# A change to a kernel

A Trainium2 kernel in raw Bass for eight cores. Each change is traced through the code before it is run; then its result is given, and at the end why.

## The inputs

From the reference program:

~~~python
kernel_name = 'mk_sandwich_d1_jaxref_r8_8caa69'
~~~

The reference program's inputs, by name, type and shape, before any split over the cores:

~~~text
L0_attn_x: float32 [16, 256, 128]
L0_attn_fw_in_w: float32 [512, 128]
L0_attn_fw_conv_w: float32 [256, 1, 4]
L0_attn_fw_conv_b: float32 [256]
L0_attn_fw_xproj_w: float32 [40, 256]
L0_attn_fw_dt_w: float32 [256, 8]
L0_attn_fw_dt_b: float32 [256]
L0_attn_fw_Alog: float32 [256, 16]
L0_attn_fw_Dp: float32 [256]
L0_attn_fw_out_w: float32 [128, 256]
L0_attn_bw_in_w: float32 [512, 128]
L0_attn_bw_conv_w: float32 [256, 1, 4]
L0_attn_bw_conv_b: float32 [256]
L0_attn_bw_xproj_w: float32 [40, 256]
L0_attn_bw_dt_w: float32 [256, 8]
L0_attn_bw_dt_b: float32 [256]
L0_attn_bw_Alog: float32 [256, 16]
L0_attn_bw_Dp: float32 [256]
L0_attn_bw_out_w: float32 [128, 256]
L0_attn_proj_w: float32 [128, 256]
L0_attn_proj_b: float32 [128]
L0_attn_ln_w: float32 [128]
L0_attn_ln_b: float32 [128]
L0_ffn_w1_w: float32 [512, 128]
L0_ffn_w1_s: float32 [512]
L0_ffn_w2_w: float32 [512, 128]
L0_ffn_w2_s: float32 [512]
L0_ffn_h1_w: float32 [512, 512]
L0_ffn_h1_s: float32 [512]
L0_ffn_h2_w: float32 [512, 512]
L0_ffn_h2_s: float32 [512]
L0_ffn_w3_w: float32 [128, 512]
L0_ffn_w3_s: float32 [128]
~~~

## The kernel

This version passes the check below. Parts that the changes do not touch are left out, as marked.

~~~python
import concourse.bass as bass
from concourse import mybir
from contextlib import ExitStack
CORES = 8
ALL_SEQS, L, C = 16, 256, 128
SEQS = ALL_SEQS // CORES
DI, NS, RANK, TAPS = 256, 16, 8, 4
HID = 512
NT = L // 128
DT = DI // 128
NQ = 2 * DT
NJ, DW = 4, 32
NK = NS // NJ
NR = 128 // DW
HL = L // 2
HT = HID // 128
EPS = 1e-5
SMALL = 2.0 ** -7
LEAST_A = 1e-18
FAR = 1e21
NDA = 3
NDB = 2
NEAR = 4
NG = 4
GT = L // NG
NREP = 2
NW = 3
TABLES = {"exp": 6, "silu": 18, "gelu": 10}
WARM = 4
WARM_UP = 10
NTAIL = 5
GROUPS = (((0,), (1,), (2, 3)), ((0, 1), (2, 3)))
def steps(text):
    return text.split()
ACT_RSTD = ("f0", "b0")
TILES = [(0, q, 0, L) for q in range(NQ)] + [(SEQS - 1, q, 0, HL) for q in range(DT)] \
    + [(SEQS - 1, q, 0, L) for q in range(DT, NQ)] + [(SEQS - 1, q, HL, HL) for q in range(DT)]
ALL_UNITS = NR * len(TILES)
ON_DVE = (ALL_UNITS - 2, ALL_UNITS - 1)
BACKS = ((0, (0, 1)), (1, (0,)), (1, (1,)))
ORDER = {
# ... lines 42 to 84 left out
    "pool": steps("f1:rstd p12 prod0 prod1 f0:du2 f0:mark2 prod2 prod3 prod4 prod5 prod6 prod7 prod8 prod9 prod10 "
# ... lines 86 to 88 left out
                   "b1:rstd_d b2:rstd_d"),
    "sp": steps("c00 cl00 ffn0 ffn1 ffn2 dstore01 rep1 ffn3 ffn4 dstore02 c01 rep2 cl01 affine rep3 c10 ffn5 ffn6 ffn7 "
                 "dstore10 rep4 c11 rep5 cl10 dstore12 cl11 ffn8 ffn9 rep6 rep7 rep8 rep9 out0 out1 out2"),
}
PE_ORDER = ORDER["pe"]
WARM = 5
STREAMS = ("f0", "f1", "b0", "b1", "b2")
def stream(step):
    if step[2:3] == ":":
        return step[:2]
    return "setup" if step in ("a_exp", "a_neg", "p12", "d_diag", "we", "fold", "w3", "taps", "tap_cols") else "scan"
def value(engine, step):
    mine = [s for s in ORDER[engine] if stream(s) == stream(step)]
    return mine.index(step) + 1
SHARED = [steps(r) for r in (
    "f0:in2 f0:in3", "f0:z0 f0:z1", "f0:z2 f0:z3", "f0:dt2 f0:dt3", "f1:in0 f1:in1", "f1:in2 f1:in3",
    "f1:z0 f1:z1", "f1:z2 f1:z3", "f1:dt0 f1:dt1", "f1:dt2 f1:dt3")] \
    + [[f"b0:{n}{m}", f"b0:{n}{m + 1}"] for n in ("a", "b", "h1_", "h2_") for m in range(0, HT, 2)] \
    + [[f"b1:{n}{m}" for m in range(HT)] for n in ("a", "b", "h1_", "h2_")]
def rounds_of(order):
    found = []
    for step in order:
        if not any(step in r for r in found):
            together = next((r for r in SHARED if step in r), [step])
            found.append(sorted(together, key=PE_ORDER.index))
    return found
BANK_ROUNDS = rounds_of([s.replace("early", "combine") for s in PE_ORDER
                         if s == "b2:early" or stream(s) not in ("setup", "scan", "b2")])
TAIL_ROUNDS = rounds_of([s for s in PE_ORDER if stream(s) == "b2" and s not in ("b2:early", "b2:combine")])
def bank_round(step):
    for rounds, banks in ((BANK_ROUNDS, NW), (TAIL_ROUNDS, NTAIL)):
        for i, r in enumerate(rounds):
            if step in r:
                return rounds, banks, i, r.index(step)
def filled(step):
    rounds, _, i, _ = bank_round(step)
    return rounds[i][-1]
def readers(step):
    s, name = step.split(":")
    n = name[-1]
    kind = name[:-1]
    if name[:4] == "warm":
        return []
    if name == "xT":
        return [("act", step)]
    if name == "combine":
        return [("act", f"{s}:x1")]
    if name == "w3":
        return [("dve", f"{s}:norm_d")]
    if kind == "dt":
        group = [g for g in GROUPS[int(s[1])] if int(n) in g][0]
        return [("dve", f"{s}:delta{group[0]}")]
    return {"in": [("dve", f"{s}:conv{n}")], "z": [("act", f"{s}:silu_z{n}")], "xd": [("act", f"{s}:xd{n}")],
            "bt": [("dve", f"{s}:diag{n}")],
            "dut": [("act", step)], "a": [("act", f"{s}:silu{n}")],
            "b": [("dve", f"{s}:mul{n}")], "h1_": [("act", f"{s}:gelu1_{n}")], "h2_": [("act", f"{s}:gelu2_{n}")]}[kind]
def unit(u):
    s, q, l, n = TILES[u // NR]
    return s, q, q // DT, u % NR, l, n
def on_pool(u):
    return u not in ON_DVE
def products_before(u, pool):
    return sum(on_pool(v) == pool for v in range(u))
def goes_on(u):
    return unit(u)[5] < L and unit(u)[4] == 0
def first_of(s, d):
    return min(u for u in range(ALL_UNITS) if unit(u)[0] == s and unit(u)[2] == d)
def build(nc, x, w, out):
    f32 = mybir.dt.float32
    ALU, ACT, AX = mybir.AluOpType, mybir.ActivationFunctionType, mybir.AxisListType
    c_dram = nc.dram_tensor("c_rows", (SEQS, 2, NS, L), f32).ap()
    delta_dram = nc.dram_tensor("delta_rows", (SEQS, NQ, DW, NR, L), f32).ap()
    x_seq = x.rearrange("s (h p) c -> s p h c", p=128)
    out_seq = out.rearrange("s (h p) c -> s p h c", p=128)
    with ExitStack() as ctx:
        def sb(name, shape, dtype=f32):
            return ctx.enter_context(nc.sbuf_tensor(name, shape, dtype))
        def sem(name):
            return ctx.enter_context(nc.semaphore(name))
        REP = sb("delta_rep", [128, NREP, NR, L])
        CR = sb("c_rep", [128, SEQS, 2, NK, L])
        DA = sb("decays", [128, NDA, NK * L])
        DG = sb("b_on_diagonals", [128, 2, NG, NS // 2, GT])
        DUT = sb("du_t", [128, NQ, NG, 128])
        PR = sb("prod", [128, 2, NR, NK, L])
        AR = sb("a_rep", [128, 2 * DT * NR, NK])
        HS = sb("state_between_stretches", [128, DT * NR, NK])
        XNT = sb("xn_t", [128, SEQS, L])
        U = sb("u", [128, SEQS, NQ, L])
        SZ = sb("silu_z", [128, SEQS, NQ, L])
        XD = sb("x_dbl", [128, SEQS, 2, L])
        RELU, EX, LN = (sb(n, [128, NQ, L]) for n in ("dt_relu", "exp_abs", "ln_exp"))
        big = sb("exp_is_large", [128, NQ, L], mybir.dt.uint8)
        DEL, DU = sb("delta", [128, SEQS, NQ, L]), sb("du", [128, NQ, L])
        X2T = sb("x2_t", [128, SEQS, L])
        first_ffn = sb("ffn_of_sequence_0", [128, 2, HT, L])
        second_ffn = sb("ffn_of_sequence_1", [128, 2, HT, L])
        XT, X1 = sb("x_tok", [128, SEQS, NT, C]), sb("x1", [128, SEQS, NT, C])
        TA = sb("normed", [128, SEQS, NT, C])
        ST, MV = sb("stats", [128, SEQS, 5, NT, 6]), sb("mean_var", [128, SEQS, 5, NT, 2])
        VE, RS = (sb(n, [128, SEQS, 5, NT]) for n in ("var_eps", "rstd"))
        ident, fold = sb("ident", [128, 128]), sb("fold", [128, DW])
        pick = sb("pick_channels_of_unit", [128, NEAR, NJ, DW])
        zeros = sb("zeros", [128, 128])
        eyes = sb("two_small_idents", [128, GT])
        mhalf, root, msmall = sb("minus_half", [128, NT]), sb("minus_root", [128, 1]), sb("minus_small", [128, 1])
        eps = sb("eps", [128, 1])
        lnw, lnb, pb, w3row = (sb(n, [128, C]) for n in ("lnw", "lnb", "proj_b_rows", "w3_s_rows"))
        n_in = sb("in_t", [128, 2, DI])
        tap_rows, tap_cols = sb("tap_rows", [2 * TAPS, DI]), sb("tap_columns", [128, DT, 2, TAPS])
        zT = sb("z_t", [128, NQ, 128])
        xpT = sb("xproj_t", [128, NQ, 128])
        dtT = sb("dt_t", [128, NQ, 128])
        P12, WE, DD = sb("proj_sum_t", [128, 128]), sb("w_eff", [128, NQ, C]), sb("d_diag", [128, NQ, 128])
        w1T, w2T = sb("w1_t", [128, HID]), sb("w2_t", [128, HID])
        h1T, h2T = sb("h1_t", [128, HT, HID]), sb("h2_t", [128, HT, HID])
        w3T = sb("w3_t", [128, HT, C])
        cols = sb("columns", [128, 3 * NQ + 4 * HT])
        cb, db, dp = (cols[:, NQ * i:NQ * (i + 1)] for i in range(3))
        s1c, s2c, h1c, h2c = (cols[:, 3 * NQ + HT * i:3 * NQ + HT * (i + 1)] for i in range(4))
        n_out = PR[:, 1, 1, 0:2, :].rearrange("p a (b c) -> p (a b) c", c=128)
        PT = PR[:, 1, 2, 0, :].rearrange("p (d c) -> p d c", d=2)
        FA, FG = ([v[:, i, :, :] for v in (first_ffn, second_ffn)] for i in range(2))
        over = FA[0]
        DB = [ctx.enter_context(nc.psum_tensor(f"dbu{i}", [128, NK, L], f32)) for i in range(NDB)]
        Y = ctx.enter_context(nc.psum_tensor("y", [128, 2, L], f32))
        BANKS = [ctx.enter_context(nc.psum_tensor(f"bank{i}", [128, 2, L], f32)) for i in range(NW)]
        TAIL_BANKS = [DB[i][:, 2 * h:2 * (h + 1), :] for h in (1, 0) for i in range(NDB)] + [Y]
        def psum(step):
            rounds, banks, i, place = bank_round(step)
            bank = (BANKS if rounds is BANK_ROUNDS else TAIL_BANKS)[i % banks]
            n = 2 * L if "rep_d" in step or "dut" in step else columns(step).stop - columns(step).start
            return bank[:, :, :].rearrange("p a l -> p (a l)")[:, n * place:n * (place + 1)]
        def squares(st, q):
            bank = bank_round(f"{st}:dt{q.start}")
            at = L * min(bank_round(f"{st}:dt{i}")[3] for i in range(q.start, q.stop))
            return BANKS[bank[2] % NW][:, :, :].rearrange("p a l -> p (a l)")[:, at:at + L * (q.stop - q.start)] \
                .rearrange("p (q l) -> p q l", l=L)
        def columns(step):
            if step[0] == "f":
                return slice(0, L)
            t = BACKS[int(step[1])][1]
            return slice(128 * t[0], 128 * (t[-1] + 1))
        def moments_of(step):
            ts = range(NT) if step[0] == "f" else BACKS[int(step[1])][1]
            return 0 if step[0] == "f" else 1 + "abcd".index(step[-1]), slice(ts[0], ts[-1] + 1)
        def aggregated(step):
            return step.replace("lvar", "aggr").replace("rstd", "aggr")
        def tokens(v):
            return v.rearrange("p (t c) -> p t c", c=C)
        def part(v, n):
            return v.rearrange("p k l -> p (k l)")[:, 0:NK * n].rearrange("p (k l) -> p k l", l=n)
        def decays(u):
            return DA[:, u % NDA, 0:NK * unit(u)[5]]
        def dbu(u):
            n = unit(u)[5]
            return flat(DB[u % NDB])[:, NK // 2 * (L - n):NK // 2 * (L + n)]
        def state(u):
            return part(PR[:, u // NR % 2, u % NR, :, :], unit(u)[5])
        def flat(v):
            return v[:, :, :].rearrange("p k l -> p (k l)")
        x_in = [sem(f"x_in{s}") for s in range(SEQS)]
        w_alog, w_cols, w_taps, w_in = sem("w_alog"), sem("w_cols"), sem("w_taps"), [sem("w_in0"), sem("w_in1")]
        padded, w_z = sem("padded"), sem("w_z")
        w_front, w_comb, w_w3, w_affine, w_ffn = (sem(n) for n in ("w_front", "w_comb", "w_w3", "w_affine", "w_ffn"))
        const_ok, zeros_ok, picked, eps_ok = sem("const_ok"), sem("zeros_ok"), sem("picked"), sem("eps_ok")
        TAKEN = {(e, k): sem(f"{e}_{k}") for e in ("pe", "act", "dve", "pool") for k in STREAMS + ("setup",)}
        dA_ready, dbu_ready = sem("dA_ready"), sem("dbu_ready")
        scan_done, prod_ready, state_kept = sem("scan_done"), sem("prod_ready"), sem("state_kept")
        pool_prod_ready = sem("pool_prod_ready")
        sums_done, gated = sem("sums_done"), sem("gated")
        rep_in = [sem(f"rep_in{i}") for i in range(NREP)]
        delta_out = [{g[0]: sem(f"delta_out{s}_{g[0]}") for g in GROUPS[s]} for s in range(SEQS)]
        c_out = [[sem(f"c_out{s}_{d}") for d in range(2)] for s in range(SEQS)]
        c_in = [[sem(f"c_in{s}_{d}") for d in range(2)] for s in range(SEQS)]
        out_done = sem("out_done")
        conv_part = sem("conv_part")
        def done(eng, engine, *steps_):
            eng.wait_ge(TAKEN[engine, stream(steps_[0])], max(value(engine, s) for s in steps_))
        def rep_ready(eng, u):
            n = u // NR
            if u < NEAR:
                done(eng, "pe", f"f0:rep_delta{u // 2}")
            elif u % NR == 0:
                eng.wait_ge(rep_in[n % NREP], 16 * NJ * ((n + 1) // NREP))
        def counts(engine, step):
            return TAKEN[engine, stream(step)]
        block = ctx.enter_context(nc.Block())
        @block.sync
        def _(sp):
            def load(dst, src, s_):
                sp.dma_start(dst, src).then_inc(s_, 16)
            def c_store(s, d):
                done(sp, "act", f"f{s}:xd{d}")
                sp.dma_start(c_dram[s, d], XD[RANK + NS:RANK + 2 * NS, s, d, :]).then_inc(c_out[s][d], 16)
            def c_load(s, d):
                sp.wait_ge(c_out[s][d], 16)
                for j in range(NJ):
                    rows = c_dram[s, d].rearrange("(m j) l -> j m l", j=NJ)[j:j + 1]
                    sp.dma_start(CR[DW * j:DW * (j + 1), s, d, :, :],
                                 rows.to_broadcast([DW, NK, L])).then_inc(c_in[s][d], 16)
            def delta_store(s, g):
                group = [t for t in GROUPS[s] if t[0] == g][0]
                q = slice(g, group[-1] + 1)
                done(sp, "dve" if s == 0 and g < DT else "pool", f"f{s}:mark{g}")
                for r in range(NR):
                    sp.dma_start(delta_dram[s, q, :, r].rearrange("q p l -> p q l"),
                                 DEL[DW * r:DW * (r + 1), s, q, :]).then_inc(delta_out[s][g], 16)
            def rep_load(n):
                s, q, _, _ = TILES[n]
                group = [g for g in GROUPS[s] if q in g][0]
                sp.wait_ge(delta_out[s][group[0]], 16 * NR)
                if n >= NREP:
                    sp.wait_ge(dA_ready, (n - NREP + 1) * NR)
                for j in range(NJ):
                    sp.dma_start(REP[DW * j:DW * (j + 1), n % NREP, :, :],
                                 delta_dram[s, q]) \
                        .then_inc(rep_in[n % NREP], 16)
            def ffn_load(i):
                if i:
                    sp.wait_ge(w_ffn, 16 * i)
                if i < 2:
                    load((w1T, w2T)[i][:, :], w[("w1_t", "w2_t")[i]], w_ffn)
                else:
                    k = (i - 2) % HT
                    load((h1T, h2T)[(i - 2) // HT][:, k, :], w[("h1_t", "h2_t")[(i - 2) // HT]][:, k, :], w_ffn)
            load(XT[:, 0, :, :], x_seq[0], x_in[0])
            load(n_in[:, 0, :], w["in_t"][:, 0, 0:DI], w_in[0])
            load(tap_rows[:, :], w["taps"].rearrange("a d (k c) -> (a d k) c", k=TAPS), w_taps)
            load(cols[:, :], w["columns"], w_cols)
            sp.wait_ge(padded, 2)
            load(xpT[:, :, 0:RANK + 2 * NS], w["xproj_t"], w_front)
            load(dtT[0:RANK, :, :], w["dt_t"], w_front)
            load(AR[:, :, :], w["a_log"], w_alog)
            load(n_in[:, 1, :], w["in_t"][:, 1, 0:DI], w_in[1])
            load(XT[:, 1, :, :], x_seq[1], x_in[1])
            load(zT[:, :, :].rearrange("p (d t) c -> p d (t c)", d=2), w["in_t"][:, :, DI:2 * DI], w_z)
            load(n_out, w["out_w"], w_comb)
            load(PT, w["proj_t"], w_comb)
            load(w3row[:, :], w["w3_s"].to_broadcast([128, C]), w_w3)
            load(w3T[:, :, :], w["w3_t"], w_w3)
            def out_store(b):
                s, ts = BACKS[b]
                done(sp, "dve", f"b{b}:res_d")
                t = slice(ts[0], ts[-1] + 1)
                sp.dma_start(out_seq[s][:, t, :], X1[:, s, t, :]).then_inc(out_done, 16)
            def take(step):
                if step == "affine":
                    load(lnw[:, :], w["ln_w"].to_broadcast([128, C]), w_affine)
                    load(lnb[:, :], w["ln_b"].to_broadcast([128, C]), w_affine)
                    load(pb[:, :], w["proj_b"].to_broadcast([128, C]), w_affine)
                elif step[:3] == "ffn":
                    ffn_load(int(step[3:]))
                elif step[:3] == "rep":
                    rep_load(int(step[3:]))
                elif step[:3] == "out":
                    out_store(int(step[3:]))
                else:
                    {"c": c_store, "cl": c_load, "dstore": delta_store}[step[:-2]](int(step[-2]), int(step[-1]))
            for step in ORDER["sp"]:
                take(step)
            sp.wait_ge(out_done, 16 * len(BACKS))
        @block.gpsimd
        def _(pool):
            def rstd(step):
                s = int(step[1]) if step[0] == "f" else BACKS[int(step[1])][0]
                n, t = moments_of(step)
                done(pool, "dve", step.replace("rstd", "var"))
                nc.gpsimd.tensor_tensor(RS[:, s, n, t], VE[:, s, n, t], mhalf[:, t], ALU.pow).then_inc(counts("pool", step), 1)
            def du(step):
                s, g = int(step[1]), [g for g in GROUPS[int(step[1])] if g[0] == int(step[-1])][0]
                q = slice(g[0], g[-1] + 1)
                done(pool, "dve", f"f{s}:delta{g[0]}")
                if s:
                    done(pool, "pe", *(f"f0:dut{i}" for i in g))
                nc.gpsimd.tensor_tensor(DU[:, q, :], DEL[:, s, q, :], U[:, s, q, :],
                                        ALU.mult).then_inc(counts("pool", step), 1)
            def mark(step):
                s, g = int(step[1]), [g for g in GROUPS[int(step[1])] if g[0] == int(step[-1])][0]
                first = 0 if g[0] < DT else L - 1
                done(pool, "pool", f"f{s}:du{g[0]}")
                nc.gpsimd.memset(DEL[:, s, g[0]:g[-1] + 1, first:first + 1], FAR).then_inc(counts("pool", step), 1)
            def sum_of_projections(step):
                pool.wait_ge(w_comb, 32)
                nc.gpsimd.tensor_tensor(P12[:, :], PT[:, 0, :], PT[:, 1, :], ALU.add).then_inc(counts("pool", step), 1)
            def scale_w3(step):
                pool.wait_ge(w_w3, 32)
                nc.gpsimd.tensor_tensor(w3T[:, :, :], w3T[:, :, :],
                                        w3row[:, :].rearrange("p (a c) -> p a c", a=1).to_broadcast([128, HT, C]),
                                        ALU.mult).then_inc(counts("pool", step), 1)
            def take(step):
                if step[:4] == "prod":
                    return product(int(step[4:]))
                name = step if step == "p12" else step.split(":")[-1].split("_")[0].rstrip("0123456789")
                {"rstd": rstd, "du": du, "mark": mark, "w": scale_w3, "p12": sum_of_projections}[name](step)
            def product(u):
                s, q, d, r, l, n = unit(u)
                if u == first_of(s, d):
                    pool.wait_ge(c_in[s][d], 16 * NJ)
                pool.wait_ge(scan_done, u + 1)
                if goes_on(u):
                    nc.gpsimd.tensor_copy(HS[:, NR * q + r, :], state(u)[:, :, n - 1]).then_inc(state_kept, 1)
                    pool.wait_ge(state_kept, sum(goes_on(v) for v in range(u + 1)))
                nc.gpsimd.tensor_tensor(state(u), state(u), CR[:, s, d, :, l:l + n], ALU.mult).then_inc(pool_prod_ready, 1)
            nc.gpsimd.memset(eps[:, :], EPS).then_inc(eps_ok, 1)
            nc.gpsimd.memset(mhalf[:, :], -0.5).then_inc(const_ok, 1)
            nc.gpsimd.memset(ident[:, :], 0.0).then_inc(const_ok, 1)
            pool.wait_ge(const_ok, 2)
            nc.gpsimd.affine_select(out=ident[:, :], in_=ident[:, :], compare_op=ALU.not_equal, fill=1.0,
                                    base=0, pattern=[[-1, 128]], channel_multiplier=1).then_inc(const_ok, 1)
            nc.gpsimd.memset(xpT[:, :, :], 0.0).then_inc(padded, 1)
            nc.gpsimd.memset(dtT[:, :, :], 0.0).then_inc(padded, 1)
            pool.wait_ge(const_ok, 3)
            for r in range(NEAR):
                i_ = nc.gpsimd.tensor_copy(pick[:, r, :, :], ident[:, DW * r:DW * (r + 1)]
                                           .rearrange("p (a d) -> p a d", a=1).to_broadcast([128, NJ, DW]))
            i_.then_inc(picked, 1)
            nc.gpsimd.tensor_tensor(eyes[:, :], ident[:, 0:GT], ident[:, GT:128], ALU.add).then_inc(picked, 1)
            nc.gpsimd.memset(root[:, :], -(3.0 ** 0.5) / 4)
            pool.wait_ge(picked, 2)
            nc.gpsimd.memset(msmall[:, :], -SMALL).then_inc(const_ok, 1)
            for step in ORDER["pool"]:
                take(step)
        @block.scalar
        def _(act):
            act_fn = nc.scalar.activation
            def load_tables(of):
                nc.scalar.add_instruction(mybir.InstLoadActFuncSet(
                    act_func_set_id=TABLES[of], name=nc.get_next_instruction_name(), engine=nc.scalar.engine, ins=[], outs=[]))
            def group(s, n):
                g = [g for g in GROUPS[s] if g[0] == n][0]
                return slice(g[0], g[-1] + 1)
            def made(step):
                done(act, "pe", filled(step))
            def take(step):
                if step[:6] == "tables":
                    return load_tables(step.split("_")[1])
                if step[:5] == "decay":
                    return decay(int(step[5:]))
                sem_ = counts("act", step)
                if step == "a_exp":
                    act.wait_ge(w_alog, 16)
                    act_fn(AR[:, :, :], AR[:, :, :], ACT.Exp).then_inc(sem_, 1)
                    return
                st, name = step.split(":")
                s = int(st[1]) if st[0] == "f" else BACKS[int(st[1])][0]
                n = int(name[-1]) if name[-1].isdigit() else None
                kind = name[:-1]
                if name[:4] in ("lvar", "rstd"):
                    i, t = moments_of(step)
                    if name[:4] == "lvar":
                        done(act, "dve", aggregated(step))
                        act.wait_ge(eps_ok, 1)
                        act_fn(VE[:, s, i, t], MV[:, s, i, t, 1], ACT.Ln, bias=eps[:, 0:1]).then_inc(sem_, 1)
                    else:
                        done(act, "act", step.replace("rstd", "lvar"))
                        act_fn(RS[:, s, i, t], VE[:, s, i, t], ACT.Exp, scale=-0.5).then_inc(sem_, 1)
                elif name == "x1":
                    done(act, "dve", f"{st}:norm_c")
                    t = BACKS[int(st[1])][1]
                    act_fn(X1[:, s, t[0]:t[-1] + 1, :], tokens(psum(f"{st}:combine")), ACT.Copy).then_inc(sem_, 1)
                elif st[0] == "f" and name == "xT":
                    made(step)
                    act_fn(XNT[:, s, :], psum(step), ACT.Copy).then_inc(sem_, 1)
                elif kind == "silu_u":
                    done(act, "dve", f"{st}:conv{n}")
                    act.wait_ge(w_cols, 16)
                    act_fn(U[:, s, n, :], U[:, s, n, :], ACT.Silu, bias=cb[:, n:n + 1]).then_inc(sem_, 1)
                elif kind == "silu_z":
                    made(f"{st}:z{n}")
                    act_fn(SZ[:, s, n, :], psum(f"{st}:z{n}"), ACT.Silu).then_inc(sem_, 1)
# ... lines 460 to 509 left out
            def decay(u):
                s, q, d, r, l, n = unit(u)
                done(act, "dve", "a_neg")
                rep_ready(act, u)
                if u >= NDA:
                    act.wait_ge(scan_done, u - NDA + 1)
                delta_ = psum(f"f0:rep_delta{u // 2}")[:, L * (u % 2):L * (u % 2 + 1)] if u < NEAR else REP[:, u // NR % NREP, r, l:l + n]
                for k in range(NK):
                    i_ = act_fn(decays(u)[:, n * k:n * (k + 1)], delta_,
                                ACT.Exp, scale=AR[:, NR * q + r, k:k + 1])
                i_.then_inc(dA_ready, 1)
# ... lines 521 to 524 left out
        def _(dve):
            def norm_of(step):
                st, name = step.split(":")
                b, n = int(st[1]), name[-1]
                if st[0] == "f":
                    return b, 0, [(t, XT[:, b, t, :]) for t in range(NT)], None
                s, ts = BACKS[b]
                if n in "ad":
                    made = f"{st}:combine" if n == "a" else f"{st}:w3"
                    return s, 1 + "abcd".index(n), [(t, tokens(psum(made))[:, i, :]) for i, t in enumerate(ts)], ("pe", made)
                made = ("dve", f"{st}:affine" if n == "b" else f"{st}:res_b")
                return s, 1 + "abcd".index(n), [(t, tokens(psum(f"{st}:combine"))[:, i, :]) for i, t in enumerate(ts)], made
            def stats(step):
                s, n, tiles, made = norm_of(step)
                if made:
                    done(dve, *made)
                else:
                    dve.wait_ge(x_in[s], 16)
                for t, src in tiles:
                    i_ = nc.vector.bn_stats(ST[:, s, n, t, :], src)
                i_.then_inc(counts("dve", step), 1)
            def aggr(step):
                s, n, tiles, _ = norm_of(step)
                done(dve, "dve", step.replace("aggr", "stats"))
                for t, _ in tiles:
                    i_ = nc.vector.bn_aggr(MV[:, s, n, t, :], ST[:, s, n, t, :])
                i_.then_inc(counts("dve", step), 1)
            def var(step):
                s, n, tiles, _ = norm_of(step)
                t = slice(tiles[0][0], tiles[-1][0] + 1)
                done(dve, "dve", step.replace("var", "aggr"))
                nc.vector.tensor_scalar(VE[:, s, n, t], MV[:, s, n, t, 1], EPS, None, ALU.add).then_inc(counts("dve", step), 1)
            def norm(step):
                s, n, tiles, _ = norm_of(step)
                done(dve, "act" if step[:2] in ACT_RSTD else "pool", step.replace("norm", "rstd"))
                for t, src in tiles:
                    i_ = nc.vector.tensor_scalar(TA[:, s, t, :], src, MV[:, s, n, t, 0:1], RS[:, s, n, t:t + 1],
                                                 ALU.subtract, ALU.mult)
                i_.then_inc(counts("dve", step), 1)
            def centre(step):
                s, n, tiles, _ = norm_of(step[:3] + "norm_a")
                dve.wait_ge(w_affine, 48)
                done(dve, "dve", step[:3] + "aggr_a")
                for t, src in tiles:
                    i_ = nc.vector.scalar_tensor_tensor(src, src, MV[:, s, n, t, 0:1], lnw[:, :],
                                                        ALU.subtract, ALU.mult)
                i_.then_inc(counts("dve", step), 1)
            def affine(step):
                s, n, tiles, _ = norm_of(step[:3] + "norm_a")
                done(dve, "dve", step[:3] + "centre")
                done(dve, "act" if step[:2] in ACT_RSTD else "pool", step[:3] + "rstd_a")
                for t, src in tiles:
                    i_ = nc.vector.scalar_tensor_tensor(src, src, RS[:, s, n, t:t + 1], lnb[:, :],
                                                        ALU.mult, ALU.add)
                i_.then_inc(counts("dve", step), 1)
            def residual(step):
                s, ts = BACKS[int(step[1])]
                t = slice(ts[0], ts[-1] + 1)
                done(dve, "dve", step.replace("res", "norm"))
                if step[-1] == "b":
                    to, other = tokens(psum(step[:3] + "combine")), XT
                else:
                    done(dve, "act", step[:3] + "x1")
                    to, other = X1[:, s, t, :], X1
                nc.vector.tensor_tensor(to, TA[:, s, t, :], other[:, s, t, :], ALU.add).then_inc(counts("dve", step), 1)
# ... lines 590 to 635 left out
            def diagonals(step):
                st, s, n = step[:2], int(step[1]), int(step[-1])
                done(dve, "pe", f"{st}:bt{n}")
                dve.wait_ge(picked, 2)
                if s:
                    dve.wait_ge(dbu_ready, NR * DT * (n + 1))
                by = [128, NG * NS // 2, GT]
                nc.vector.tensor_tensor(DG[:, n, :, :, :].rearrange("p g m t -> p (g m) t"),
                                        eyes[:, :].rearrange("p (a t) -> p a t", a=1).to_broadcast(by),
                                        psum(f"{st}:bt{n}")[:, 0:NG * NS // 2].rearrange("p (m a) -> p m a", a=1).to_broadcast(by),
                                        ALU.mult).then_inc(counts("dve", step), 1)
            def multiply(step):
                st, m = step[:2], int(step[-1])
                done(dve, "pe", filled(f"{st}:b{m}"))
                done(dve, "act", f"{st}:silu{m}")
                h_ = FA[BACKS[int(st[1])][0]][:, m, columns(step)]
                nc.vector.scalar_tensor_tensor(h_, psum(f"{st}:b{m}"), s2c[:, m:m + 1], h_, ALU.mult, ALU.mult).then_inc(counts("dve", step), 1)
            def gate(step):
                i = int(step[-1])
                s, q, l, n = TILES[i]
                done(dve, "act", f"f{s}:silu_z{q}")
                dve.wait_ge(sums_done, i + 1)
                nc.vector.tensor_tensor(SZ[:, s, q, l:l + n], Y[:, 0, 0:n], SZ[:, s, q, l:l + n], ALU.mult).then_inc(gated, 1)
# ... lines 659 to 698 left out
            def scan(u):
# ... lines 700 to 707 left out
                if l:
                    dve.wait_ge(state_kept, len([v for v in range(ALL_UNITS) if goes_on(v)]))
                    for k in range(NK):
                        t = slice(n * k, n * (k + 1))
# ... lines 712 to 719 left out
            def product(u):
                s, q, d, r, l, n = unit(u)
                dve.wait_ge(c_in[s][d], 16 * NJ)
                dve.wait_ge(scan_done, u + 1)
                nc.vector.tensor_tensor(state(u), state(u), CR[:, s, d, :, l:l + n], ALU.mult).then_inc(prod_ready, 1)
# ... lines 725 to 728 left out
        def _(pe):
            mm = nc.tensor.matmul
            def free(step):
                rounds, banks, i, place = bank_round(step)
                if i >= banks and place == 0:
                    for earlier in rounds[i - banks]:
                        if "rep_delta" in earlier:
                            pe.wait_ge(dA_ready, 2 * int(earlier[-1]) + 2)
                        else:
                            for reader in readers(earlier):
                                done(pe, *reader)
            def combine(b, qs, first, last):
                s, ts = BACKS[b]
                o = psum(f"b{b}:combine")
                for i, t in enumerate(ts):
                    tok = slice(128 * t, 128 * (t + 1))
                    if first:
                        mm(o[:, C * i:C * (i + 1)], XNT[:, s, tok], P12[:, :], start=(i == 0), stop=False)
                        mm(o[:, C * i:C * (i + 1)], ident[:, :], pb[:, :], start=False, stop=False)
                    for q in qs:
                        i_ = mm(o[:, C * i:C * (i + 1)], SZ[:, s, q, tok], WE[:, q, :], start=False,
                                stop=(last and q == qs[-1] and i == len(ts) - 1))
                return i_
            def keep_warm():
                for _ in range(WARM):
                    mm(flat(DB[1])[:, 0:DI], ident[:, :], n_in[:, 0, 0:DI], start=True, stop=True)
            def delta_b_u(u):
                s, q, d, r, l, n = unit(u)
                if u == 1:
                    done(pe, "dve", "we")
                if u >= NDB:
                    pe.wait_ge(scan_done, u - NDB + 1)
                if r == 0:
                    done(pe, "act", f"f{s}:dut{q}")
                if u == first_of(s, d):
                    done(pe, "dve", f"f{s}:diag{d}")
                at = NK // 2 * (L - n)
                for g in range(l // GT, (l + n) // GT):
                    for j in range(NJ):
                        for h in range(2):
                            rows = slice(GT * h, GT * (h + 1))
                            o = flat(DB[u % NDB])[DW * j:DW * (j + 1), at + NK // 2 * n * h:at + NK // 2 * n * (h + 1)]
                            o = o.rearrange("p (k l) -> p k l", l=n)[:, :, GT * g - l:GT * (g + 1) - l]
                            i_ = mm(o, DUT[rows, q, g, DW * r:DW * (r + 1)], DG[rows, d, g, j:NS // 2:NJ, :],
                                    start=True, stop=True)
                i_.then_inc(dbu_ready, 1)
            def sums(i):
                s, q, l, n = TILES[i]
                if i >= 1:
                    pe.wait_ge(gated, i)
                done(pe, "act", f"f{s}:silu_u{q}")
                done(pe, "dve", "d_diag")
                for r in range(NR):
                    c = slice(DW * r, DW * (r + 1))
                    mm(Y[c, 0, 0:n], DD[:, q, c], U[:, s, q, l:l + n], start=True, stop=False)
                if products_before(NR * (i + 1), False):
                    pe.wait_ge(prod_ready, products_before(NR * (i + 1), False))
                pe.wait_ge(pool_prod_ready, products_before(NR * (i + 1), True))
                for k in range(NK):
                    for r in range(NR):
                        i_ = mm(Y[DW * r:DW * (r + 1), 0, 0:n], fold[:, :], part(PR[:, i % 2, r, :, :], n)[:, k, :],
                                start=False, stop=(k == NK - 1))
                i_.then_inc(sums_done, 1)
            def take(step):
                if step == "warm":
                    return keep_warm()
                if step[:4] == "sums":
                    return sums(int(step[4:]))
                if step[:3] == "dbu":
                    return delta_b_u(int(step[3:]))
                sem_ = counts("pe", step)
                if step == "taps":
                    pe.wait_ge(w_taps, 16)
                    pe.wait_ge(const_ok, 3)
                    for t in range(DT):
                        n = 2 * TAPS
                        i_ = nc.tensor.transpose(DB[0][:, 0, n * t:n * (t + 1)], tap_rows[:, 128 * t:128 * (t + 1)], ident[0:n, 0:n])
                    i_.then_inc(sem_, 1)
                    return
                if step == "we":
                    pe.wait_ge(w_comb, 32)
                    for q in range(NQ):
                        i_ = mm(DB[1][:, q // 2, C * (q % 2):C * (q % 2 + 1)], n_out[:, q, :], PT[:, q // DT, :],
                                start=(q == 0), stop=(q == NQ - 1))
                    i_.then_inc(sem_, 1)
                    return
                st, name = step.split(":")
                s = int(st[1])
                n = int(name[-1]) if name[-1].isdigit() else None
                kind = name if n is None or name == "w3" else name[:-1]
                if kind == "early":
                    free(f"{st}:combine")
                    done(pe, "dve", "we")
                    done(pe, "pool", "p12")
                    pe.wait_ge(w_affine, 48)
                    pe.wait_ge(gated, len(TILES) - 1)
                    combine(s, [2, 3, 0], True, False).then_inc(sem_, 1)
                    return
                if step != "b2:combine":
                    free(step)
                o = psum(step)
                if kind == "warm":
                    for _ in range(WARM):
                        i_ = mm(o[:, 0:128], zeros[:, :], zeros[:, :], start=True, stop=True)
                elif kind == "xT":
                    done(pe, "dve", f"{st}:norm" + ("_c" if st[0] == "b" else ""))
                    pe.wait_ge(const_ok, 3)
                    sq, ts = BACKS[s] if st[0] == "b" else (s, range(NT))
                    for i, t in enumerate(ts):
                        i_ = nc.tensor.transpose(o[:, 128 * i:128 * (i + 1)], TA[:, sq, t, :], ident[:, :])
                elif kind == "rep_delta":
                    pe.wait_ge(picked, 1)
                    done(pe, "dve", "f0:mark0")
                    for r in range(2):
                        i_ = mm(o[:, L * r:L * (r + 1)], pick[:, 2 * n + r, :, :].rearrange("p j d -> p (j d)"),
                                DEL[:, 0, 0, :], start=(r == 0), stop=(r == 1))
                elif kind == "bt":
                    pe.wait_ge(w_front, 32)
                    done(pe, "act", *(f"{st}:silu_u{DT * n + t}" for t in range(DT)))
                    for g in range(NG):
                        for t in range(DT):
                            for i in range(128 // DW):
                                b = RANK + NS // 2 * (DW * i // GT)
                                i_ = mm(o[DW * i:DW * (i + 1), NS // 2 * g:NS // 2 * (g + 1)],
                                        U[:, s, DT * n + t, GT * g + DW * i % GT:][:, 0:DW], xpT[:, DT * n + t, b:b + NS // 2],
                                        start=(t == 0), stop=(t == DT - 1))
                elif kind == "dut":
                    g = [g for g in GROUPS[s] if n in g][0]
                    done(pe, "dve" if s == 0 and n < DT else "pool", f"{st}:du{g[0]}")
                    pe.wait_ge(const_ok, 3)
                    for g in range(NG):
                        for i in range(128 // DW):
                            i_ = mm(o[DW * i:DW * (i + 1), 128 * g:128 * (g + 1)], DU[:, n, GT * g + DW * i % GT:][:, 0:DW],
                                    ident[:, :], start=True, stop=True)
                elif kind == "in":
                    d, t = n // DT, n % DT
                    done(pe, "act", f"{st}:xT")
                    pe.wait_ge(w_in[d], 16)
                    i_ = mm(o, n_in[:, d, 128 * t:128 * (t + 1)], XNT[:, s, :], start=True, stop=True)
                elif kind == "z":
                    done(pe, "act", f"{st}:xT")
                    pe.wait_ge(w_z, 16)
                    i_ = mm(o, zT[:, n, :], XNT[:, s, :], start=True, stop=True)
                elif kind == "xd":
                    pe.wait_ge(w_front, 32)
                    done(pe, "act", *(f"{st}:silu_u{DT * n + t}" for t in range(DT)))
                    for t in range(DT):
                        i_ = mm(o, xpT[:, DT * n + t, :], U[:, s, DT * n + t, :],
                                start=(t == 0), stop=(t == DT - 1))
                elif kind == "dt":
                    done(pe, "act", f"{st}:xd{n // DT}")
                    i_ = mm(o, dtT[:, n, :], XD[:, s, n // DT, :], start=True, stop=True)
                elif kind == "combine":
                    pe.wait_ge(w_affine, 48)
                    done(pe, "dve", "we")
                    done(pe, "pool", "p12")
                    pe.wait_ge(gated, (NQ, len(TILES) - 2, len(TILES))[s])
                    i_ = combine(s, [1], False, True) if s == 2 else combine(s, range(NQ), True, True)
                elif kind in ("a", "b"):
                    pe.wait_ge(w_ffn, 16 * (2 + 2 * HT))
                    done(pe, "act", f"{st}:xT")
                    if s == 2:
                        pe.wait_ge(scan_done, ALL_UNITS)
                        pe.wait_ge(gated, len(TILES))
                    i_ = mm(o, {"a": w1T, "b": w2T}[kind][:, 128 * n:128 * (n + 1)], X2T[:, BACKS[int(step[1])][0], columns(step)],
                            start=True, stop=True)
                elif kind in ("h1_", "h2_"):
                    w_, src = {"h1_": (h1T, FA[BACKS[s][0]]), "h2_": (h2T, FG[BACKS[s][0]])}[kind]
                    made, of = {"h1_": ("dve", "mul"), "h2_": ("act", "gelu1_")}[kind]
                    done(pe, made, *(f"{st}:{of}{k}" for k in range(HT)))
                    for k in range(HT):
                        i_ = mm(o, w_[:, k, 128 * n:128 * (n + 1)], src[:, k, columns(step)], start=(k == 0), stop=(k == HT - 1))
                elif kind == "w3":
                    done(pe, "pool", "w3")
                    for k in range(HT):
                        done(pe, "act", f"{st}:gelu2_{k}")
                        for i, t in enumerate(BACKS[s][1]):
                            i_ = mm(o[:, C * i:C * (i + 1)], FA[BACKS[s][0]][:, k, 128 * t:128 * (t + 1)], w3T[:, k, :],
                                    start=(k == 0 and i == 0), stop=(k == HT - 1 and i == len(BACKS[s][1]) - 1))
                i_.then_inc(sem_, 1)
            def warm_up(n):
                for _ in range(n):
                    mm(BANKS[NW - 1][:, 0, 0:128], zeros[:, :], zeros[:, :], start=True, stop=True)
            pe.wait_ge(zeros_ok, 1)
            warm_up(WARM_UP)
            for step in PE_ORDER:
                take(step)
                if step == "f0:xT":
                    warm_up(2)
def kernel(L0_attn_x, L0_attn_proj_w, L0_attn_proj_b, L0_attn_ln_w, L0_attn_ln_b, **rest):
    import numpy as _np
    import concourse.bacc as _bacc
    from concourse import mybir as _mybir
    from concourse.bass_utils import run_bass_kernel_spmd as _run
    def both(name):
        return _np.stack([_np.asarray(rest[f"L0_attn_{d}_{name}"]) for d in ("fw", "bw")])
    def ffn(name):
        return _np.asarray(rest[f"L0_ffn_{name}"])
    def columns(v):
        return v.reshape(-1, 128).T
    def rows_on_partitions(w_t):
        return w_t.reshape(-1, 128, w_t.shape[-1]).transpose(1, 0, 2)
    laid = {
        "x": _np.asarray(L0_attn_x),
        "in_t": both("in_w").transpose(2, 0, 1),
        "taps": both("conv_w")[:, :, 0, :].transpose(0, 2, 1).reshape(1, 2, -1),
        "xproj_t": rows_on_partitions(both("xproj_w").transpose(0, 2, 1).reshape(2 * DI, -1)),
        "dt_t": both("dt_w").transpose(2, 0, 1).reshape(RANK, NQ, 128),
        "a_log": both("Alog").reshape(2, DI // DW, DW, NK, NJ).transpose(4, 2, 0, 1, 3).reshape(128, -1, NK),
        "columns": _np.concatenate([columns(v) for v in (both("conv_b"), both("dt_b"), both("Dp"), ffn("w1_s"),
                                                         ffn("w2_s"), ffn("h1_s"), ffn("h2_s"))], axis=1),
        "out_w": both("out_w").transpose(1, 0, 2).reshape(128, NQ, 128),
        "proj_t": _np.asarray(L0_attn_proj_w).T.reshape(2, C, C).transpose(1, 0, 2),
        "proj_b": _np.asarray(L0_attn_proj_b).reshape(1, C),
        "ln_w": _np.asarray(L0_attn_ln_w).reshape(1, C),
        "ln_b": _np.asarray(L0_attn_ln_b).reshape(1, C),
        "w1_t": ffn("w1_w").T, "w2_t": ffn("w2_w").T,
        "h1_t": rows_on_partitions(ffn("h1_w").T), "h2_t": rows_on_partitions(ffn("h2_w").T),
        "w3_t": rows_on_partitions(ffn("w3_w").T), "w3_s": ffn("w3_s").reshape(1, C),
    }
    nc = _bacc.Bacc("TRN2", target_bir_lowering=False, num_devices=1)
    arrays, args = [{} for _ in range(CORES)], {}
    for name, a in laid.items():
        shares = _np.split(a, CORES) if name == "x" else [a] * CORES
        for core, share in enumerate(shares):
            arrays[core][f"in_{name}_dram"] = _np.ascontiguousarray(share)
        args[name] = nc.dram_tensor(f"in_{name}_dram", shares[0].shape, _mybir.dt.from_np(a.dtype), kind="ExternalInput").ap()
    out = nc.dram_tensor("out_0_dram", (SEQS, L, C), _mybir.dt.float32, kind="ExternalOutput").ap()
    build(nc, args.pop("x"), args, out)
    r = _run(nc, arrays, core_ids=list(range(CORES)))
    return _np.concatenate([r.results[core]["out_0_dram"] for core in range(CORES)], axis=0)
~~~

## The check

Each version is built for the chip and then run in the instruction-level simulator with its race detector on. The run must end, and the outputs must be finite and agree with the reference within bounds. A version can fail by a data race, a semaphore race, a deadlock, NaN or inf, wrong values, a read of memory that it has not written, or a refusal by the build. The simulator fills memory that was never written with NaN and refuses most reads of bytes that still belong to an earlier tile.

## Change 1, to the kernel above

~~~diff
--- before.py
+++ after.py
@@ -250,7 +250,8 @@
         x_in = [sem(f"x_in{s}") for s in range(SEQS)]
         w_alog, w_cols, w_taps, w_in = sem("w_alog"), sem("w_cols"), sem("w_taps"), [sem("w_in0"), sem("w_in1")]
         padded, w_z = sem("padded"), sem("w_z")
-        w_front, w_comb, w_w3, w_affine, w_ffn = (sem(n) for n in ("w_front", "w_comb", "w_w3", "w_affine", "w_ffn"))
+        w_front, w_comb, w_w3, w_affine = (sem(n) for n in ("w_front", "w_comb", "w_w3", "w_affine"))
+        w_ffn = [sem("w_ffn_even"), sem("w_ffn_odd")]
         const_ok, zeros_ok, picked, eps_ok = sem("const_ok"), sem("zeros_ok"), sem("picked"), sem("eps_ok")
         TAKEN = {(e, k): sem(f"{e}_{k}") for e in ("pe", "act", "dve", "pool") for k in STREAMS + ("setup",)}
         dA_ready, dbu_ready = sem("dA_ready"), sem("dbu_ready")
@@ -283,6 +284,7 @@
                 sp.dma_start(c_dram[s, d], XD[RANK + NS:RANK + 2 * NS, s, d, :]).then_inc(c_out[s][d], 16)
             def c_load(s, d):
                 sp.wait_ge(c_out[s][d], 16)
+                two_at_a_time(c_in[s][d], 16 * NJ)
                 for j in range(NJ):
                     rows = c_dram[s, d].rearrange("(m j) l -> j m l", j=NJ)[j:j + 1]
                     sp.dma_start(CR[DW * j:DW * (j + 1), s, d, :, :],
@@ -300,18 +302,23 @@
                 sp.wait_ge(delta_out[s][group[0]], 16 * NR)
                 if n >= NREP:
                     sp.wait_ge(dA_ready, (n - NREP + 1) * NR)
+                two_at_a_time(rep_in[n % NREP], 16 * NJ * ((n + 1) // NREP))
                 for j in range(NJ):
                     sp.dma_start(REP[DW * j:DW * (j + 1), n % NREP, :, :],
                                  delta_dram[s, q]) \
                         .then_inc(rep_in[n % NREP], 16)
+            in_flight = []
+            def two_at_a_time(landed, count):
+                if len(in_flight) == 2:
+                    sp.wait_ge(*in_flight.pop(0))
+                in_flight.append((landed, count))
             def ffn_load(i):
-                if i:
-                    sp.wait_ge(w_ffn, 16 * i)
+                two_at_a_time(w_ffn[i % 2], 16 * (i // 2 + 1))
                 if i < 2:
-                    load((w1T, w2T)[i][:, :], w[("w1_t", "w2_t")[i]], w_ffn)
+                    load((w1T, w2T)[i][:, :], w[("w1_t", "w2_t")[i]], w_ffn[i % 2])
                 else:
                     k = (i - 2) % HT
-                    load((h1T, h2T)[(i - 2) // HT][:, k, :], w[("h1_t", "h2_t")[(i - 2) // HT]][:, k, :], w_ffn)
+                    load((h1T, h2T)[(i - 2) // HT][:, k, :], w[("h1_t", "h2_t")[(i - 2) // HT]][:, k, :], w_ffn[i % 2])
             load(XT[:, 0, :, :], x_seq[0], x_in[0])
             load(n_in[:, 0, :], w["in_t"][:, 0, 0:DI], w_in[0])
             load(tap_rows[:, :], w["taps"].rearrange("a d (k c) -> (a d k) c", k=TAPS), w_taps)
@@ -885,7 +892,8 @@
                     pe.wait_ge(gated, (NQ, len(TILES) - 2, len(TILES))[s])
                     i_ = combine(s, [1], False, True) if s == 2 else combine(s, range(NQ), True, True)
                 elif kind in ("a", "b"):
-                    pe.wait_ge(w_ffn, 16 * (2 + 2 * HT))
+                    for pieces in w_ffn:
+                        pe.wait_ge(pieces, 16 * (1 + HT))
                     done(pe, "act", f"{st}:xT")
                     if s == 2:
                         pe.wait_ge(scan_done, ALL_UNITS)
~~~

### Trace

**Step 1, the hunks.**
- Hunk 1: `w_ffn` turns from one semaphore into a list of two, `w_ffn_even` and `w_ffn_odd`.
- Hunk 2: `c_load` calls `two_at_a_time(c_in[s][d], 16 * NJ)` between its `c_out` wait and its four DMAs into `CR`.
- Hunk 3: `rep_load` calls it with `rep_in[n % NREP]` and `16 * NJ * ((n + 1) // NREP)`. The list `in_flight` and its helper are added. `ffn_load` loses `sp.wait_ge(w_ffn, 16 * i)` and increments `w_ffn[i % 2]`.
- Hunk 4: the PE steps `a` and `b` wait for both halves at `16 * (1 + HT)`.
- No buffer, bank, shape or DMA operand changes.

**Step 2, names and build.** `c_load` and `rep_load` mention `two_at_a_time` above its `def`. All three are closures of the same SP function, and their first call comes from `for step in ORDER["sp"]`, below every definition. `in_flight.append` and `pop` mutate the list without rebinding it, so no unbound local arises. The tuple `(landed, count)` unpacks into the two arguments of `sp.wait_ge`. Semaphores: the printed list comes to 68 before (24 of them in `TAKEN`) and 69 after. The Trainium skill's overview gives 256 per core, so space is ample.

**Step 3, the queue by hand.** Only `cl`, `ffn` and `rep` steps enter it. In the order of `ORDER["sp"]`:
- cl00: length 0, append (c_in00, 64).
- ffn0: append (even, 16).
- ffn1: wait c_in00 ≥ 64, append (odd, 16).
- ffn2: wait even ≥ 16, append (even, 32).
- rep1: wait odd ≥ 16, append (rep_in1, 64·(2//2) = 64).
- ffn3: wait even ≥ 32, append (odd, 32).
- ffn4: wait rep_in1 ≥ 64, append (even, 48).
- rep2: wait odd ≥ 32, append (rep_in0, 64·(3//2) = 64).
- cl01: wait even ≥ 48, append (c_in01, 64).
- rep3: wait rep_in0 ≥ 64, append (rep_in1, 128).
- ffn5: wait c_in01 ≥ 64, append (odd, 48).
- ffn6: wait rep_in1 ≥ 128, append (even, 64).
- ffn7: wait odd ≥ 48, append (odd, 64).
- rep4: wait even ≥ 64, append (rep_in0, 128).
- rep5: wait odd ≥ 64, append (rep_in1, 192).
- cl10: wait rep_in0 ≥ 128, append (c_in10, 64).
- cl11: wait rep_in1 ≥ 192, append (c_in11, 64).
- ffn8: wait c_in10, append (even, 80). ffn9: wait c_in11, append (odd, 80).
- rep6: wait even ≥ 80, append (rep_in0, 192). rep7: wait odd ≥ 80, append (rep_in1, 256).
- rep8: wait rep_in0 ≥ 192, append (rep_in0, 256). rep9: wait rep_in1 ≥ 256, append (rep_in1, 320).

**Step 4, can a count be unreachable?** Is rep_in0 off by one, since rep0 is never loaded? Its first load is rep2: four DMAs of 16 give 64, matching 3//2 = 1. rep4 gives 128, rep6 192, rep8 256. rep_in1 gets rep1 64, rep3 128, rep5 192, rep7 256, rep9 320. Each c_in gets 4·16 = 64 once. Even receives ffn0, 2, 4, 6, 8, hence 16 to 80, and odd receives ffn1, 3, 5, 7, 9 likewise. Every waited value equals the total of DMAs already issued on that semaphore.

**Step 5, deadlock through SP.** An entry is appended before its own DMAs, but it is popped only by a later call, after those DMAs were issued. The skill's DMA page says DMA engines do not wait on semaphores, so an issued transfer lands without help from a compute engine. Each new wait therefore ends on its own. The blocking waits on `c_out`, `delta_out`, `dA_ready` and the `done` calls keep their places and values. SP gains only finite delays, and no cycle can be added by them.

**Step 6, two DMAs sharing a semaphore.** The DMA page warns that with two DMAs in flight on one semaphore, early engine increments of the later one can satisfy a wait meant for the earlier. Does an ffn pair overlap on one half? ffn0 is waited at ffn2 itself, before ffn2's load. ffn1 is waited at rep1, before ffn3. ffn2 is waited at ffn3, before ffn4. ffn3 is waited at rep2, before ffn5. ffn4 is waited at cl01, before ffn6. ffn5 is waited at ffn7 itself. ffn6 is waited at rep4, before ffn8, and ffn7 at rep5, before ffn9. No half ever has two loads in flight; the tightest pairs, ffn0/ffn2 and ffn5/ffn7, close on the pop that precedes `load`.

**Step 7, the rep and c semaphores.** The four DMAs of one load share a semaphore, yet every wait asks for the full sum, which needs all four. Could rep3 fill rep_in1 while someone waits for 64? rep3 first waits `dA_ready ≥ 16`. Decay 8 through 15 is ordered behind the ACT wait for rep_in1 ≥ 64 in `rep_ready`, so that wait has passed. SP's own wait for 64 came at ffn4, earlier in its order. The same holds for rep4 behind `dA_ready ≥ 24`, and onward: SP's wait for a slot value always precedes its next issue into that slot. At rep8, rep_in0 ≥ 192 is waited just before the load that moves it towards 256. Each c_in has one batch only.

**Step 8, the consumer of the weights.** Before, PE waited for `16 * (2 + 2 * HT)` = 160, all ten loads. Now it waits for 16·5 = 80 on each half, which again is five full loads each. `w1T` and `h1T` chunks and `w2T` and `h2T` chunks are all inside that sum. The `h1_` and `h2_` matmuls follow in the PE stream and depend on mul and gelu results of `a` and `b`, so they read landed data. `b0` is the first user and also waits; later streams repeat satisfied waits.

**Step 9, what the removed serial wait carried.** `sp.wait_ge(w_ffn, 16 * i)` ordered each weight load behind the previous one. Their destinations are `w1T`, `w2T` and separate `[:, k, :]` chunks of `h1T` and `h2T`, each written once. Two may now be in flight, for example ffn0 and ffn1 both before any weight wait, but they touch disjoint bytes and read DRAM inputs that nobody writes. The WAR guards on `REP` rest on `dA_ready`, and `CR` has a distinct `[s, d]` region per load. `affine` stays outside the queue and has its own semaphore with a wait for 48, so its three transfers are unaffected.

**Step 10, left-out lines.** Parts of scan, setup, convolve, soft and take are absent. Whether one of them names `w_ffn` cannot be seen; the printed users are all converted.

**Step 11, weighing.** No fault was found. The riskiest new access is the overlap of ffn loads on split semaphores, ending in the PE reads of `w1T` and `w2T`. It is closed by `pe.wait_ge(pieces, 16 * (1 + HT))` on both halves, with the pops keeping each half to one load in flight. The version is expected to pass.

Verdict before the run: it passes the check (chance of passing: 95 in 100).

### Result

The version passed the check.

## Why change 1 passed

A near version failed with a semaphore race:

~~~text
SemaphoreRace: SP (I-78) waits for semaphore $113 w_ffn >= 16, which can be met by SP (I-74) (incremented it to 16) and also by SP (I-76) (incremented it to 32): on hardware the wait may pass after either.
~~~

From that version to this one:

~~~diff
--- before.py
+++ after.py
@@ -251,5 +251,6 @@
         w_alog, w_cols, w_taps, w_in = sem("w_alog"), sem("w_cols"), sem("w_taps"), [sem("w_in0"), sem("w_in1")]
         padded, w_z = sem("padded"), sem("w_z")
-        w_front, w_comb, w_w3, w_affine, w_ffn = (sem(n) for n in ("w_front", "w_comb", "w_w3", "w_affine", "w_ffn"))
+        w_front, w_comb, w_w3, w_affine = (sem(n) for n in ("w_front", "w_comb", "w_w3", "w_affine"))
+        w_ffn = [sem("w_ffn_even"), sem("w_ffn_odd")]
         const_ok, zeros_ok, picked, eps_ok = sem("const_ok"), sem("zeros_ok"), sem("picked"), sem("eps_ok")
         TAKEN = {(e, k): sem(f"{e}_{k}") for e in ("pe", "act", "dve", "pool") for k in STREAMS + ("setup",)}
@@ -313,10 +314,10 @@
                 in_flight.append((landed, count))
             def ffn_load(i):
-                two_at_a_time(w_ffn, 16 * (i + 1))
+                two_at_a_time(w_ffn[i % 2], 16 * (i // 2 + 1))
                 if i < 2:
-                    load((w1T, w2T)[i][:, :], w[("w1_t", "w2_t")[i]], w_ffn)
+                    load((w1T, w2T)[i][:, :], w[("w1_t", "w2_t")[i]], w_ffn[i % 2])
                 else:
                     k = (i - 2) % HT
-                    load((h1T, h2T)[(i - 2) // HT][:, k, :], w[("h1_t", "h2_t")[(i - 2) // HT]][:, k, :], w_ffn)
+                    load((h1T, h2T)[(i - 2) // HT][:, k, :], w[("h1_t", "h2_t")[(i - 2) // HT]][:, k, :], w_ffn[i % 2])
             load(XT[:, 0, :, :], x_seq[0], x_in[0])
             load(n_in[:, 0, :], w["in_t"][:, 0, 0:DI], w_in[0])
@@ -892,5 +893,6 @@
                     i_ = combine(s, [1], False, True) if s == 2 else combine(s, range(NQ), True, True)
                 elif kind in ("a", "b"):
-                    pe.wait_ge(w_ffn, 16 * (2 + 2 * HT))
+                    for pieces in w_ffn:
+                        pe.wait_ge(pieces, 16 * (1 + HT))
                     done(pe, "act", f"{st}:xT")
                     if s == 2:
~~~

The weak place is the overlap of two weight loads. With one counter, `two_at_a_time(w_ffn, 16 * (i + 1))` let ffn0 and ffn1 be issued before SP waited at ffn2 for 16. The message shows this: SP (I-78) waits for `w_ffn >= 16`, which I-74 (to 16) or I-76 (to 32) can meet. Likely I-74 is ffn0's load and I-76 is ffn1's. The rule comes from the message, and the DMA page agrees: two DMAs in flight on one semaphore can fill each other's count, so a wait for 16 does not say which load landed.

The passing version uses `two_at_a_time(w_ffn[i % 2], 16 * (i // 2 + 1))` and loads into `w_ffn[i % 2]`. Each half then has at most one load in flight: ffn0 is awaited at ffn2, ffn1 at rep1, ffn5 at ffn7, each before the next load on its half. Every awaited value has one source. PE waits for 16·5 = 80 on both halves, all ten loads.

The kernel before the change was protected by `sp.wait_ge(w_ffn, 16 * i)`, which kept one weight load in flight. The rep and c waits ask for the sum of all four DMAs per batch, and SP awaits each batch before its next issue on that semaphore.

On a chip. No chip run of this version is shown, and a pass in the simulator leaves that open.

The trace in hindsight. The forecast was right, and step 6 decided it: it checked each half for two loads in flight and found none; the near run confirms that danger. Two steps carry false numbers. The first is step 2: "the printed list comes to 68 before" and "69 after"; the printed list sums to 67 before and 68 after, still far below 256. The second is step 7: `NR` is 4, so rep3 waits for `dA_ready` ≥ 8, not 16, and rep4 for 12, not 24; the decays of tile 1, which stand behind `rep_in1` ≥ 64, are 4 through 7, not 8 through 15. Its argument holds with the right numbers, since `dA_ready` ≥ 8 needs decays 4 through 7. The queue walk of step 3, the counts of steps 4, 6 and 8 and the `rep_in` values of step 7 recount correctly. Step 7 rests on the order of decays on ACT, and step 8's "`b0` is the first user" on the PE order, both in left-out lines. The pass settles, for the simulator, the doubts about those orders and about unseen users of `w_ffn` in step 10.

To carry over. When a change lets two DMA loads overlap, walk the issue queue and check for each wait that every load on its semaphore that it does not count is ordered after that wait or after the landing of the loads it counts; then check that the consumer waits for the full total on every split semaphore.
